# A change to a kernel

A Trainium2 kernel in raw Bass. Each change is traced through the code before it is run; then its result is given, and at the end why.

## The inputs

From the reference program:

~~~python
kernel_name = 'mk_recurrent_d2_jaxref_r4_040c70'
~~~

The reference program's inputs, by name, type and shape:

~~~text
L0_attn_x: float32 [1, 2048, 512]
L0_attn_Wk: float32 [512, 512]
L0_attn_Wv: float32 [512, 512]
L0_attn_Wr: float32 [512, 512]
L0_attn_Wo: float32 [512, 512]
L0_attn_tm_k: float32 [1, 1, 512]
L0_attn_tm_v: float32 [1, 1, 512]
L0_attn_tm_r: float32 [1, 1, 512]
L0_attn_time_decay: float32 [512]
L0_attn_time_first: float32 [512]
L0_attn_ln_g: float32 [512]
L0_attn_ln_b: float32 [512]
L0_ffn_gate_w: float32 [2, 512]
L0_ffn_w_gate: float32 [2, 2048, 512]
L0_ffn_w_up: float32 [2, 2048, 512]
L0_ffn_w_down: float32 [2, 512, 2048]
L1_attn_Wq_sem: float32 [512, 512]
L1_attn_Wk_sem: float32 [512, 128]
L1_attn_Wq_geo: float32 [512, 512]
L1_attn_Wk_geo: float32 [512, 128]
L1_attn_Wv: float32 [512, 256]
L1_attn_Wo: float32 [1024, 512]
L1_attn_logit_scale: float32 [16]
L1_ffn_shared_w1: float32 [2, 512, 352]
L1_ffn_shared_b1: float32 [2, 352]
L1_ffn_shared_w2: float32 [2, 352, 512]
L1_ffn_shared_b2: float32 [2, 512]
L1_ffn_routed_w1: float32 [16, 512, 352]
L1_ffn_routed_b1: float32 [16, 352]
L1_ffn_routed_w2: float32 [16, 352, 512]
L1_ffn_routed_b2: float32 [16, 512]
L1_ffn_centroids: float32 [16, 512]
L1_ffn_bias: float32 [16]
~~~

## The kernel

This version passes the check below. Parts that the changes do not touch are left out, as marked.

~~~python
from contextlib import ExitStack
import concourse.bass as bass
from concourse import mybir
F32 = mybir.dt.float32
F32R = mybir.dt.float32r
ALU = mybir.AluOpType
ACT = mybir.ActivationFunctionType
AX = mybir.AxisListType
P = 128
D = 512
KC = D // P
T = 2048
NT = T // P
TB = 4
BLK = T // TB
TPB = BLK // P
WCOLS = 3072
H, HKV, DV = 16, 4, 64
# ... lines 19 to 23 left out
class Pools:
# ... lines 25 to 27 left out
    def sb(self, name, shape, dt=F32):
        return self.ctx.enter_context(self.nc.sbuf_tensor(f"{self.tag}_{name}", shape, dt))
    def ps(self, name, shape, dt=F32):
        return self.ctx.enter_context(self.nc.psum_tensor(f"{self.tag}_ps_{name}", shape, dt))
    def sem(self, name):
        self.sems.append(self.nc.alloc_semaphore(f"{self.tag}_{name}"))
        return self.sems[-1]
# ... lines 35 to 37 left out
class Chain:
    def __init__(self, eng, sem, base=0):
        self.eng, self.sem, self.n = eng, sem, base
    def __call__(self, ins):
        self.n = self.n + 1
        ins.then_inc(self.sem, 1)
        self.eng.wait_ge(self.sem, self.n)
def shared_experts_stage(nc, A, router, keep, xnT_dram, rows_dram, base_dram):
# ... lines 46 to 48 left out
    with ExitStack() as ctx:
# ... lines 50 to 74 left out
        def _(sp):
            env.sync(sp)
            for b in range(TB):
                tiles = slice(TPB * b, TPB * b + TPB)
                for s in (HI, LO):
                    sp.dma_start(f32(xn[s][:, tiles]).rearrange("p t c n -> p t (c n)"),
                                 xnT_dram[s, tiles, :, :].rearrange("t p n -> p t n")).then_inc(s_parts[b], 16)
# ... lines 82 to 102 left out
        def _(act):
# ... lines 104 to 108 left out
            for k in range(G * TB):
# ... lines 110 to 112 left out
                for f in range(FC):
# ... lines 114 to 116 left out
                    nc.scalar.activation(h32[f][:], hb[f][:], ACT.Relu, bias=b1[:, f, g:g + 1]).then_inc(s_h32, 1)
# ... lines 118 to 181 left out
def logits_tensor(nc, pe, moving, wt, s_wt, yb, lgT, s_lgT, ident, E, ps, s_lg, s_parts=None):
    pe.wait_ge(s_wt, 1)
    for b in range(TB):
# ... lines 185 to 190 left out
        last.then_inc(s_lg, 1)
    pe.wait_ge(s_lgT, TB)
    for t in range(NT):
        last = nc.tensor.transpose(ps[:, t, :], lgT[t // TPB][:, t % TPB * P:(t % TPB + 1) * P], ident[0:E, 0:E])
    last.then_inc(s_lg, 1)
# ... lines 196 to 198 left out
RBLOCKS = (4, 2, 1, 1)
RB = len(RBLOCKS) + 1
RG = 16
RW = KC * 2 * P + D
def front_stage(nc, A, keep, xT_dram, xs_dram):
    E = 2
# ... lines 205 to 211 stand in the diff
        of_case = consts[:, P + 2 * NT + RP + 1:]
        ones = a.sb("ones", [P, P])
        eps = a.sb("eps", [P, 1])
        stats = a.sb("stats", [P, NT, 6])
# ... lines 216 to 242 stand in the diff
        s_var = a.sem("var_ready")
        s_std = a.sem("std_ready")
        s_rstd = a.sem("rstd_ready")
        s_xn = a.sem("xn_ready")
# ... lines 247 to 255 stand in the diff
        s_pos = a.sem("places_ready")
        s_scat = a.sem("rows_scattered")
        block = ctx.enter_context(nc.Block())
        y = keep.y
        def tiles(b):
            return slice(TPB * b, TPB * b + TPB)
        @block.sync
# ... lines 263 to 274 stand in the diff
                cols = slice(b * BLK, (b + 1) * BLK)
                sp.dma_start(xT_dram[:, :, cols], whole[:, :, cols]).then_inc(s_out, 16)
            sp.wait_ge(s_out, 16 * TB)
        @block.gpsimd
        def _(pool):
            for b in range(TB - 1):
                pool.wait_ge(s_pos, b + 1)
                for t in range(TPB * b, TPB * b + TPB):
# ... lines 283 to 289 stand in the diff
            nc.vector.memset(eps[:], 1e-5).then_inc(s_set, 1)
            nc.vector.memset(ones[:], 1.0).then_inc(s_set, 1)
            nc.vector.memset(cum[:, 0:1], 0.0).then_inc(s_set, 1)
            def statistics(b):
                if b:
                    dve.wait_ge(s_x[b], 16)
                for t in range(TPB * b, TPB * b + TPB):
                    if b == 0:
                        dve.wait_ge(s_x0[t], 16)
                    nc.vector.bn_stats(stats[:, t, :], y[:, t, :]).then_inc(s_st, 1)
            def aggregate(b):
# ... lines 301 to 404 stand in the diff
                pe.wait_ge(s_xn, t + 1)
                if t >= 4:
                    pe.wait_ge(s_wh, t - 3)
# ... lines 408 to 447 stand in the diff
    DOWN = KC * GU
    PR = 2 * P
    QR = 4 * P
    BLOCK_OF = [b for b, size in enumerate(RBLOCKS) for _ in range(size)] + [RB - 1]
    FIRST_OF = [BLOCK_OF.index(b) for b in range(RB)]
# ... lines 453 to 456 left out
    def tiles(n):
        return RT * (n // NI) + START[n % NI]
    def sums(n):
        return (2 * NI - 1) * (n // NI) + 2 * (n % NI)
    with ExitStack() as ctx:
# ... lines 462 to 464 left out
        y = keep.rows
        ident = a.sb("ident", [P, P])
        raw = [a.sb(f"raw{i}", [P, RW]) for i in range(2)]
# ... lines 468 to 473 stand in the diff
        yb = [a.ps(f"y{i}", [P, D]) for i in range(2)]
        hp = a.ps("h32", [P, QR])
        turned = a.ps("x", [P, KC, P])
# ... lines 477 to 483 left out
        s_whi = a.sem("w_hi_ready")
        s_w = a.sem("w_ready")
        s_hid = a.sem("hidden_summed")
# ... lines 487 to 492 stand in the diff
        s_yadd = a.sem("y_added")
        s_scat = a.sem("rows_scattered")
        s_out = a.sem("y_stored")
        block = ctx.enter_context(nc.Block())
# ... lines 497 to 503 left out
        def walk(i, first, step):
# ... lines 505 to 515 left out
        def _(sp):
            expert, row = {}, {}
            def row_at(b):
                if b not in row:
                    row[b] = sp.value_load(keep.table[0:1, RB - 1 + b:RB + b], min_val=0,
                                           max_val=PR * (RP - RBLOCKS[b]))
                return row[b]
            def single_at():
                if RB not in row:
                    row[RB] = sp.value_load(keep.table[0:1, 2 * RB - 1:2 * RB], min_val=0, max_val=T - P)
                return row[RB]
            def expert_at(b):
                if b not in expert:
                    at = b if b < RB - 1 else 2 * RB - 2
                    expert[b] = sp.value_load(keep.table[0:1, at:at + 1], min_val=0, max_val=1)
                return expert[b]
            def rows_of(dram, t):
                b = BLOCK_OF[t // 2]
                if b == RB - 1:
                    return dram[bass.ds(single_at(), P), :] if dram is xs_dram else dram[t * P:(t + 1) * P, :]
                return dram[bass.ds(row_at(b) + (t - 2 * FIRST_OF[b]) * P, P), :]
# ... lines 537 to 541 left out
            def load_w(f):
                g, b = f // RB, f % RB
                src = w_dram[bass.ds(expert_at(b) + 2 * g, 1), :, :].rearrange("g p n -> p (g n)")
                if f >= 2:
                    sp.wait_ge(s_w, f - 1)
# ... lines 547 to 562 stand in the diff
            load_w(4)
            for t in range(8, RT):
                load_x(t)
            for f in range(RB, RB * RG):
                load_w(f)
# ... lines 568 to 572 left out
        def _(pool):
            def fill(i, m, *_):
                b = m % RB
                pool.wait_ge(s_whi, 2 * RB * i + m + 1)
                nc.gpsimd.tensor_tensor(w[b][LO][:], raw[m % 2][:], f32(w[b][HI][:]), ALU.subtract).then_inc(s_w, 1)
            for t in range(NT - TPB, NT):
                nc.gpsimd.indirect_dma_start(
                    out=xs_dram, out_offset=bass.IndirectOffsetOnAxis(ap=keep.place[:, t:t + 1], axis=0),
                    in_=y[:, t, :], in_offset=None).then_inc(s_scat, 16)
            pool.wait_ge(s_w, RB - 2)
            def body(i, first, last):
                for j in range(2):
                    for u in range(NI):
                        filled(i, j, u, last, fill)
            pairs(pool, body)
        @block.scalar
        def _(act):
            def fill(i, m, fresh):
                b = m % RB
                act.wait_ge(s_raw[m % 2], 16 * RB * i + 16 * (m // 2 + 1))
                if not fresh:
                    used = FIRST_OF[b] + (RBLOCKS[b] if b < RB - 1 else 1)
                    act.wait_ge(s_y, 2 * RT * i + RT * (m // RB - 1) + min(2 * used, RT))
                nc.scalar.copy(w[b][HI][:], raw[m % 2][:]).then_inc(s_whi, 1)
# ... lines 597 to 606 stand in the diff
                    act.wait_ge(s_hid, 2 * (2 * NI - 1) * i + sums(n) + 1)
                    if not isinstance(k, int) or k >= 2:
# ... lines 609 to 616 left out
                    if not isinstance(k, int) or k >= 2:
                        act.wait_ge(s_y, 2 * RT * i + tiles(n - 1))
# ... lines 619 to 622 left out
                    filled(i, j, u, last, fill)
                walk(i, first, step)
            pairs(act, body)
        @block.vector
        def _(dve):
            def x_low(t):
                dve.wait_ge(s_xhi, t + 1)
# ... lines 630 to 640 stand in the diff
                    dve.wait_ge(s_y, 2 * RT * i + g + 1)
                    if fresh:
# ... lines 643 to 645 left out
            def body(i, first, last):
                def step(k, n, j, u, start, entering):
                    cols = slice(0, ITEMS[u] * P)
                    prior = [] if start else list(range(ITEMS[(u - 1) % NI]))
                    ahead, behind = prior[:(len(prior) + 1) // 2], prior[(len(prior) + 1) // 2:]
                    fresh = first and n <= NI
# ... lines 652 to 683 left out
        def _(pe):
# ... lines 685 to 724 left out
            def body(i, first, last):
                def step(k, n, j, u, start, entering):
                    prior = [] if start else list(range(ITEMS[(u - 1) % NI]))
                    ahead, behind = prior[:(len(prior) + 1) // 2], prior[(len(prior) + 1) // 2:]
# ... lines 729 to 733 left out
                    if START[u] // 2 in FIRST_OF:
                        pe.wait_ge(s_w, 2 * RB * i + RB * j + ITEM_BLOCK[u] + 1)
# ... lines 736 to 755 left out
def time_mix_stage(nc, A, keep, xT_dram, ys_dram, x1_dram, rows_dram, xnT_dram):
# ... lines 757 to 760 left out
    with ExitStack() as ctx:
# ... lines 762 to 767 left out
        E = [a.sb(f"e{i}", [P, 4, BLK]) for i in range(2)]
# ... lines 769 to 775 left out
        rstd = a.sb("rstd", [P, BLK])
# ... lines 777 to 781 left out
        mv = a.sb("mv", [P, TPB, nc.vector.BN_AGGR_DIM])
# ... lines 783 to 790 left out
        eps = a.sb("eps", [P, 1])
        one = a.sb("one", [P, 1])
# ... lines 793 to 800 left out
        s_set = a.sem("constants_set")
# ... lines 802 to 836 left out
        s_gd = a.sem("last_half_gated")
# ... lines 838 to 951 left out
        def _(pool):
            pool.wait_ge(s_set, 5)
# ... lines 954 to 980 left out
            def gather(j):
# ... lines 982 to 984 left out
                nc.gpsimd.indirect_dma_start(
                    out=g[t][:], out_offset=None, in_=ys_dram,
                    in_offset=bass.IndirectOffsetOnAxis(ap=keep.pos[:, j:j + 1], axis=0)).then_inc(s_g[t], 16)
# ... lines 988 to 1025 left out
        def _(dve):
            nc.vector.memset(mean_w[:], 1.0 / D).then_inc(s_set, 1)
            nc.vector.memset(eps[:], 1e-5).then_inc(s_set, 1)
            nc.vector.memset(one[:], 1.0).then_inc(s_set, 1)
            nc.vector.memset(state[:, :, :, 0:1], 0.0).then_inc(s_set, 1)
            nc.vector.memset(x[:, :, 0:1], 0.0).then_inc(s_set, 1)
            dve.wait_ge(s_set, 5)
            nc.vector.memset(state[:, PP, :, 0:1], -1e38).then_inc(s_set, 1)
# ... lines 1034 to 1047 left out
            def peak(s):
                b, c = s // KC, s % KC
                pp = state[:, PP, c, :]
                if s == 0:
                    dve.wait_ge(s_set, 6)
# ... lines 1053 to 1078 left out
            def divide(s):
                b, c = s // KC, s % KC
                dve.wait_ge(s_den, s + 1)
                nc.vector.reciprocal(den[s % 2][:], den[s % 2][:]).then_inc(s_rc, 1)
# ... lines 1083 to 1087 left out
            def centre(b):
                dve.wait_ge(s_mean, b + 1)
                for h in range(2):
                    cs = slice(2 * h, 2 * h + 2)
                    nc.vector.tensor_tensor(wkv[b % 2][:, cs], wkv[b % 2][:, cs],
                                            mq[:].unsqueeze(1).to_broadcast([P, 2, BLK]), ALU.subtract).then_inc(s_ctr, 1)
            def norm(b):
                dve.wait_ge(s_std, b + 1)
                nc.vector.reciprocal(rstd[:], rstd[:]).then_inc(s_rs, 1)
                dve.wait_ge(s_rs, b + 1)
                for h in range(2):
                    cs = slice(2 * h, 2 * h + 2)
                    dve.wait_ge(s_sq, 2 * b + h + 1)
                    nc.vector.tensor_tensor(wkv[b % 2][:, cs], wkv[b % 2][:, cs],
                                            rstd[:].unsqueeze(1).to_broadcast([P, 2, BLK]), ALU.mult).then_inc(s_nrm, 1)
# ... lines 1103 to 1107 left out
            def moments(j):
# ... lines 1109 to 1113 left out
                nc.vector.bn_aggr(mv[:, t, :], stats[:, t, :]).then_inc(s_ag, 1)
            def invert(k):
                pair = slice(k % 2 * 2, k % 2 * 2 + 2)
                dve.wait_ge(s_sd, k + 1)
                nc.vector.reciprocal(istd[:, pair], istd[:, pair]).then_inc(s_is, 1)
# ... lines 1119 to 1125 left out
            def low(j):
# ... lines 1127 to 1233 left out
        def _(act):
# ... lines 1235 to 1251 left out
            def gates(b, pair):
# ... lines 1253 to 1265 left out
            def std(b):
                act.wait_ge(s_var, b + 1)
                need(act, s_nrm, 2 * b)
                nc.scalar.activation(rstd[:], mq[:], ACT.Sqrt, bias=eps[:]).then_inc(s_std, 1)
            def affine(b):
                for c in range(KC):
                    act.wait_ge(s_nrm, 2 * b + c // 2 + 1)
                    nc.scalar.activation(wkv[b % 2][:, c, :], wkv[b % 2][:, c, :], ACT.Identity,
                                         bias=half_gb[:, 1, c:c + 1], scale=half_gb[:, 0, c:c + 1]).then_inc(s_aff, 1)
# ... lines 1275 to 1332 left out
        def _(pe):
# ... lines 1334 to 1360 left out
            def gates(b, pair):
# ... lines 1362 to 1398 left out
            def turn(j):
                if j == 0:
                    pe.wait_ge(s_id, 16)
                pe.wait_ge(s_y, j + 1)
                need(pe, s_lo, j if j < LAST else j - 3 if j >= LAST + 4 else 0)
                out = turned(j)[:].rearrange("p (c n) -> p c n", n=P) if j >= LAST else tx[:]
                for c in range(KC):
                    last = nc.tensor.transpose(out[:, c, :], y[j % 2][:, c * P:(c + 1) * P], ident[:])
                last.then_inc(s_t, 1)
# ... lines 1408 to 1451 left out
def top4_router(nc, A, keep):
    E, TOP = 16, 4
    def router(a, yb):
# ... lines 1455 to 1458 left out
        bias = a.sb("bias", [P, E])
        lower = a.sb("lower", [P, E, E])
        consts = a.sb("consts", [P, P + 2 * NT + 16 + MU + 2 * MS])
        tri, ids, keep_on = consts[:, 0:P], consts[:, P:P + NT], consts[:, P + NT:P + 2 * NT]
        at = P + 2 * NT
        starts, unit_no = consts[:, at:at + 16], consts[:, at + 16:at + 16 + MU]
        single_no, over_no = consts[:, at + 16 + MU:at + 16 + MU + MS], consts[:, at + 16 + MU + MS:]
        ones = a.sb("ones", [P, P])
        sc = a.sb("scores", [P, NT, E])
        rank = a.sb("rank", [P, NT, E])
        sel = a.sb("sel", [P, NT, E])
        red = a.sb("red", [P, NT])
        gt = a.sb("greater", [P, 4, E * E])
        eq = a.sb("equal", [P, 4, E * E])
        tiles = a.sb("tiles", [P, E])
# ... lines 1474 to 1479 left out
        counts = a.ps("counts", [P, 2, NT, E])
        ps = yb[0][:, 0:NT * E].rearrange("p (t e) -> p t e", e=E)
        s_in = a.sem("router_loaded")
        s_c = a.sem("router_chain")
        s_cen = a.sem("centroids_ready")
        s_lg = a.sem("logits_summed")
# ... lines 1486 to 1491 left out
        total, cum = (m[:, 0:E * NT].rearrange("p (e t) -> p e t", t=NT) for m in flat)
# ... lines 1493 to 1503 left out
        link = Chain(nc.vector, s_c)
# ... lines 1505 to 1550 left out
        def places(dve):
            link(nc.vector.tensor_tensor(place, counts[:, 0], cum.rearrange("p e t -> p t e"), ALU.add))
            link(nc.vector.tensor_tensor(prod, place, ends[:].unsqueeze(1).to_broadcast([P, NT, E]), ALU.is_ge))
            link(nc.vector.tensor_tensor(prod, prod, jump[:].unsqueeze(1).to_broadcast([P, NT, E]), ALU.mult))
            link(nc.vector.tensor_tensor(place, place, prod, ALU.add))
            for s in range(TOP):
                link(nc.vector.tensor_scalar(mine, rank[:], float(s), None, ALU.is_equal))
                link(nc.vector.tensor_tensor(prod, mine, place, ALU.mult))
                link(nc.vector.tensor_reduce(keep.row4[:, s, :], prod, AX.X, ALU.add))
# ... lines 1560 to 1595 left out
        def logits(pe, b, s_part):
            if b == 0:
                pe.wait_ge(s_cen, 1)
            pe.wait_ge(s_part, 32)
            for c in range(KC):
                for n, (p, q) in enumerate(PASSES):
                    last = nc.tensor.matmul(yb[b][0:E, :], cen[p][:, c, :], keep.xn[q][:, TPB * b:TPB * b + TPB, c, :],
                                            start=(c == 0 and n == 0), stop=(c == KC - 1 and n == 2))
            last.then_inc(s_lg, 1)
        def turn(pe):
            pe.wait_ge(s_lgT, TB)
            for t in range(NT):
                last = nc.tensor.transpose(ps[:, t, :], lgT[t // TPB][:, t % TPB * P:(t % TPB + 1) * P], ident[0:E, 0:E])
            last.then_inc(s_lg, 1)
# ... lines 1610 to 1617 left out
        env.logits, env.turn, env.tensor_step = logits, turn, tensor_step
# ... lines 1619 to 1622 left out
MP, MS = 31, 17
# ... lines 1624 to 1889 left out
def kv_tiles(nc, ctx, keep):
    def pair(name, shape):
        return [ctx.enter_context(nc.sbuf_tensor(f"{name}{'hl'[s]}", shape, F32R, side="right")) for s in (HI, LO)]
    keep.kbd = pair("kbd", [P, HKV, 2, 32])
    keep.kwin = pair("kwin", [P, HKV, 2, WIN])
    keep.vbd = pair("vbd", [P, HKV, 2, 2, DV])
    keep.vwin = pair("vwin", [P, 2, HKV, 3, DV])
    keep.kq = pair("kq", [P, 2, HKV, 4, 32])
def raw_tiles(nc, ctx, keep):
    keep.raw_o = ctx.enter_context(nc.sbuf_tensor("raw_o", [P, KC * 2 * D], F32, side="right"))
    keep.raw_q = ctx.enter_context(nc.sbuf_tensor("raw_q", [P, KC, 2 * D], F32, side="right"))
def folded_tiles(nc, ctx, keep):
    keep.vw = ctx.enter_context(nc.sbuf_tensor("folded_v", [P, 2, HKV, D], F32R, side="right"))
    keep.mq = ctx.enter_context(nc.sbuf_tensor("folded_q", [P, 2, KC, D], F32R, side="right"))
    keep.wqg = [ctx.enter_context(nc.sbuf_tensor(f"wq_geo{'hl'[s]}", [P, KC, D], F32R, side="right")) for s in (HI, LO)]
# ... lines 1905 to 1920 left out
        sel = a.sb("sel", [P, 2, HKV, P], F32R)
        bK = [a.ps(f"k{i}", [P, BLK]) for i in range(2)]
        bX = [a.ps(f"kx{i}", [P, BLK]) for i in range(2)]
        bS = a.ps("sem", [P, WIN + 32])
# ... lines 1925 to 1946 left out
        s_c = a.sem("bar_chain")
# ... lines 1948 to 1970 left out
        s_pre = a.sem("window_weights_loaded")
# ... lines 1972 to 2197 left out
def window_stage(nc, A, keep, xnT_dram, last_dram):
    PAIRS, W0 = 8, NT - 2
    with ExitStack() as ctx:
# ... lines 2201 to 2213 left out
        scale = a.sb("scale", [P, D])
# ... lines 2215 to 2322 left out
        def _(act):
# ... lines 2324 to 2357 left out
            def exps(u):
# ... lines 2359 to 2361 left out
                for h in range(4):
                    nc.scalar.activation(sw[u % 2][:, h, :], qb[u % 2][:, h // 2, h % 2 * WIN:(h % 2 + 1) * WIN], ACT.Exp,
                                         bias=negm[u % 2][:, h:h + 1]).then_inc(s_we, 1)
                act.wait_ge(s_pps, u + 1)
                nc.scalar.activation(pp[u % 2][:], pp[u % 2][:], ACT.Exp).then_inc(s_ppe, 1)
            def probs(u):
                act.wait_ge(s_inv, u + 1)
                for h in range(2):
                    nc.scalar.activation(sw[u % 2][:, h, :], sw[u % 2][:, h, :], ACT.Copy,
                                         scale=winv[u % 2][:, h:h + 1]).then_inc(s_pa, 1)
# ... lines 2372 to 2397 left out
        def _(dve):
# ... lines 2399 to 2461 left out
            def shift(u):
                g, i = u // 2, u % 2
                dve.wait_ge(s_ws, u + 1)
                nc.vector.tensor_reduce(mw[:], qb[u % 2][:].rearrange("p c (h k) -> p (c h) k", k=WIN), AX.X, ALU.max)\
                  .then_inc(s_mw, 1)
                dve.wait_ge(s_mw, u + 1)
                dve.wait_ge(s_npm, 4)
                if u >= 2:
                    dve.wait_ge(s_we, 4 * (u - 1))
                nc.vector.scalar_tensor_tensor(negm[u % 2][:], mw[:], -1.0, npm[i][:, 4 * g:4 * g + 4],
                                               ALU.mult, ALU.min).then_inc(s_negm, 1)
                dve.wait_ge(s_negm, u + 1)
                if u >= 2:
                    dve.wait_ge(s_ppt, u - 1)
                nc.vector.tensor_tensor(pp[u % 2][:], psw[i][:, 4 * g:4 * g + 4, :],
                                        negm[u % 2][:].unsqueeze(2).to_broadcast([P, 4, 32]), ALU.add).then_inc(s_pps, 1)
# ... lines 2478 to 2519 left out
        def _(pe):
# ... lines 2521 to 2595 left out
            def turn(u):
                if u:
                    pe.wait_ge(s_plo, 3 * u)
                else:
                    pe.wait_ge(s_psw, 2)
                for x in range(2):
                    if x == 0:
                        pe.wait_ge(s_pa, 2 * u + 2)
                    else:
                        pe.wait_ge(s_pb, u + 1)
                    for h in range(2):
                        for kt in range(2):
                            last = nc.tensor.transpose(xb[x][:, 2 * h + kt, :], sw[u % 2][:, 2 * x + h, kt * P:(kt + 1) * P],
                                                       ident[:])
                    last.then_inc(s_pt, 1)
                pe.wait_ge(s_ppp, u + 1)
                nc.tensor.transpose(tb[:, 0:P], pp[u % 2][:].rearrange("p h k -> p (h k)"), ident[:]).then_inc(s_ppt, 1)
# ... lines 2613 to 2645 left out
def attention_stage(nc, A, keep, xnT_dram, base_dram, ys_dram, x1_dram, last_dram, out_dram):
    NR, TOP, NX = NT - 2, 4, 3
    ORDER = [NT - 2, NT - 1] + list(range(NR))
    with ExitStack() as ctx:
# ... lines 2650 to 2691 left out
        s_exp = a.sem("exponentials")
# ... lines 2693 to 2776 left out
        def _(act):
# ... lines 2778 to 2780 left out
            for n in range(NT + 1):
                if 0 <= n - 2 < NR:
                    act.wait_ge(s_sub, n - 1)
                    nc.scalar.activation(p[:], p[:], ACT.Exp).then_inc(s_exp, 1)
                if n >= 1:
# ... lines 2786 to 2789 left out
                    nc.scalar.activation(th[:], z[k % 2][:], ACT.Tanh, scale=0.5).then_inc(s_th, 1)
# ... lines 2791 to 2803 left out
        def _(dve):
            def shift(i):
                dve.wait_ge(s_sc, i + 1)
                src = sb_[i % 2][:]
                if i == 0:
                    nc.vector.tensor_tensor(p[:], src, mmul[:].unsqueeze(1).to_broadcast([P, H, 32]), ALU.mult)\
                      .then_inc(s_m0, 1)
                    dve.wait_ge(s_m0, 1)
                    nc.vector.tensor_tensor(p[:], p[:], madd_raw[:, 0, :].unsqueeze(1).to_broadcast([P, H, 32]), ALU.add)\
                      .then_inc(s_m0, 1)
                    dve.wait_ge(s_m0, 2)
                    src = p[:]
                nc.vector.tensor_reduce(mx[:], src, AX.X, ALU.max).then_inc(s_max, 1)
                dve.wait_ge(s_max, i + 1)
                if i:
                    dve.wait_ge(s_tp, i)
                nc.vector.tensor_tensor(p[:], src, mx[:].unsqueeze(2).to_broadcast([P, H, 32]), ALU.subtract)\
                  .then_inc(s_sub, 1)
            def probs(i):
                dve.wait_ge(s_exp, i + 1)
# ... lines 2824 to 2827 left out
                nc.vector.tensor_reduce(inv[:], p[:], AX.X, ALU.add).then_inc(s_sum, 1)
                dve.wait_ge(s_sum, i + 1)
                nc.vector.reciprocal(inv[:], inv[:]).then_inc(s_inv, 1)
# ... lines 2831 to 2958 left out
def program(nc, A, out):
    with ExitStack() as ctx:
        def scratch(name, shape=(T, D)):
            return nc.dram_tensor(name, shape, F32, kind="Internal").ap()
        x1, xT = scratch("x1"), scratch("xT", (P, KC, T))
        xnT, base, xn_rows = scratch("xnT", (2, NT, P, KC * P)), scratch("base"), scratch("xn_rows")
        keep = Keep()
        def parts(c, tag, shape):
            return [c.enter_context(nc.sbuf_tensor(f"{tag}{'hl'[s]}", shape, F32R)) for s in (HI, LO)]
        xs, ys = scratch("xs"), scratch("ys", (RT * P, D))
        keep.sums = ctx.enter_context(nc.sbuf_tensor("xn_sums", [P, KC, 2 * NT], F32))
        with ExitStack() as c0:
            keep.pos = c0.enter_context(nc.sbuf_tensor("pos", [P, NT], mybir.dt.uint32))
            keep.top = c0.enter_context(nc.sbuf_tensor("top", [P, NT], F32))
            keep.table = c0.enter_context(nc.sbuf_tensor("table", [P, 2 * RB], mybir.dt.int32))
# ... lines 2974 to 2979 stand in the diff
            front_stage(nc, A, keep, xT, xs)
            routed_ffn_stage(nc, A["ffn_w"], xs, ys, A["ident"], keep)
            c_rows.close()
            time_mix_stage(nc, A, keep, xT, ys, x1, xn_rows, xnT)
        ys1, last = scratch("ys1", (MG * P, D)), scratch("last", (2 * P, D))
        with ExitStack() as c:
            keep.pos4 = c.enter_context(nc.sbuf_tensor("pos4", [P, 4, NT], mybir.dt.uint32))
            keep.row4 = c.enter_context(nc.sbuf_tensor("row4", [P, 4, NT], F32))
            keep.idx = c.enter_context(nc.sbuf_tensor("token_list", [P, MG], mybir.dt.uint32))
            keep.gate4 = c.enter_context(nc.sbuf_tensor("gate4", [P, 4, NT], F32))
            keep.ids = c.enter_context(nc.sbuf_tensor("ids", [P, NT], F32))
            keep.expert = c.enter_context(nc.sbuf_tensor("expert", [P, MU], mybir.dt.int32))
# ... lines 2992 to 3004 left out
def kernel(**inp):
# ... lines 3006 to 3009 left out
    arrays, A = {}, {}
    def give(name, a):
        a = np.ascontiguousarray(a)
        arrays["in_" + name] = a
        A[name] = nc.dram_tensor("in_" + name, a.shape, mybir.dt.from_np(a.dtype), kind="ExternalInput").ap()
    def chunks(wt, cols):
        k, m = wt.shape
        return wt.reshape(k // P, P, m // cols, cols).transpose(2, 1, 0, 3)
# ... lines 3018 to 3024 stand in the diff
    give("ffn_w", np.concatenate([gu, dn], axis=3).transpose(0, 2, 1, 3).reshape(2 * RG, P, RW))
    p_, t_ = np.arange(P, dtype=np.float32)[:, None], np.arange(NT, dtype=np.float32)[None, :]
    expert_of, row_of = [], []
    for n in range(RP + 1):
        left, first, second = n, 0, n
        for size in RBLOCKS:
            mine = left >= size
            expert_of.append(0 if mine else 1)
            row_of.append(2 * P * (first if mine else second))
            if mine:
                left, first = left - size, first + size
            else:
                second = second + size
# ... lines 3038 to 3071 left out
    wks, wkg, wv = (inp["L1_attn_" + n].reshape(KC, P, -1) for n in ("Wk_sem", "Wk_geo", "Wv"))
    swapped = wkg.reshape(KC, P, HKV, 2, 16)[:, :, :, ::-1].reshape(KC, P, HKV * 32)
    give("att_kv", np.concatenate([wks, wkg, swapped, wv], axis=2).transpose(1, 0, 2))
    give("att_q", np.concatenate([inp["L1_attn_Wq_" + n].reshape(KC, P, -1) for n in ("sem", "geo")], axis=2)
         .transpose(1, 0, 2))
    give("att_o", inp["L1_attn_Wo"].reshape(8, P, D).transpose(1, 0, 2).reshape(P, 4, 2 * D))
    give("att_qT", inp["L1_attn_Wq_sem"].T.reshape(HKV, P, D).transpose(1, 0, 2))
# ... lines 3079 to 3085 left out
    S = np.concatenate([-sin, sin] * HKV)
    give("att_krope", np.stack([C, S], axis=1).reshape(P, 2, TB, BLK).transpose(2, 0, 1, 3))
    give("att_qrope", np.stack([cos, -sin, sin]).reshape(3, 16, NT, P).transpose(3, 2, 0, 1))
    sel = np.zeros((P, 2, HKV, P), f4)
# ... lines 3090 to 3106 left out
~~~

## The check

Each version is built for the chip and then run in the instruction-level simulator with its race detector on. The run must end, and the outputs must be finite and agree with the reference within bounds. A version can fail by a data race, a semaphore race, a deadlock, NaN or inf, wrong values, a read of memory that it has not written, or a refusal by the build. The simulator fills memory that was never written with NaN and refuses most reads of bytes that still belong to an earlier tile. The race detector takes semaphore waits and drains, with what follows from them, as order. Queue order serves between TensorE's matmuls and transposes, except in the row-tile case below; on another engine it does not order a compute instruction's write after an earlier compute instruction's read, whatever the distance. It also counts as data races, when nothing orders them, two engines on one PSUM bank and 32-partition quadrant, reads included; two matmuls from different row tiles of one tiling mode into one bank and quadrant; and two Pool instructions in which different Q7 cores both read or both write the same 16 partitions, the cores being counted from each operand's start partition. A wait on an engine's compute instruction covers its earlier compute instructions. Most reads of SBUF or PSUM bytes last written under another tensor's name are refused, padding included.

## Change 1, to the kernel above

~~~diff
--- before.py
+++ after.py
@@ -205,7 +205,8 @@
     with ExitStack() as ctx:
         a = Pools(nc, ctx, "front")
         ident = a.sb("ident", [P, P])
-        gw = a.sb("gate_w", [P, KC, E])
+        gates = a.sb("gates", [1, E, D])
+        gdiff = a.sb("gate_diff", [1, D])
         consts = a.sb("consts", [P, P + 2 * NT + (2 * RB - 1) * (RP + 1)])
         tri, behind, start = consts[:, 0:P], consts[:, P:P + NT], consts[:, P + NT:P + 2 * NT]
         case_no = consts[:, P + 2 * NT:P + 2 * NT + RP + 1]
@@ -216,27 +217,31 @@
         mv = a.sb("mv", [P, NT, 2])
         rstd = a.sb("rstd", [P, NT])
         whole = a.sb("whole", [P, KC, T])
-        lg = a.sb("logits", [P, NT, E])
-        red = a.sb("red", [P, NT])
-        pr = a.sb("probs", [P, NT, E])
+        terms = [a.sb(f"terms{i}", [P, D]) for i in range(2)]
+        lg = a.sb("logits", [P, NT])
+        shift = a.sb("shift", [P, NT])
         sel = a.sb("sel", [P, NT])
+        preset = a.sb("preset", [P, 1])
+        offset = a.sb("offset", [P, NT])
         cum = a.sb("cum", [P, NT + 1])
         back = a.sb("back", [P, NT])
         count0 = a.sb("count0", [P, 1])
         tiles0 = a.sb("tiles0", [P, 1])
-        paired = a.sb("paired", [P, 1])
         other = a.sb("other", [P, NT])
-        low = a.sb("low", [P, NT])
         table = a.sb("table", [P, 2 * RB])
         cases = a.sb("cases", [P, RP + 1])
         choice = a.sb("choice", [P, 2 * RB - 2, RP + 1])
         banks = [a.ps(f"xT{i}", [P, KC, P]) for i in range(4)]
-        lp = [a.ps(f"logits{i}", [P, TPB, E]) for i in range(2)]
-        cp = [a.ps(f"count{i}", [P, TPB + 1]) for i in range(2)]
+        gd = a.ps("gate_rows", [P, D])
+        counts2 = [a.ps(f"counts{i}", [P, TPB + 1]) for i in range(2)]
+        cp_all = counts2[(TB - 1) % 2][:, TPB:TPB + 1]
         s_x0 = [a.sem(f"x_tile_loaded{t}") for t in range(TPB)]
         s_x = [a.sem(f"x_block_loaded{b}") for b in range(TB)]
         s_id = a.sem("ident_loaded")
-        s_gw = a.sem("gate_w_loaded")
+        s_gw = a.sem("gates_loaded")
+        s_gd = a.sem("gate_diff_ready")
+        s_gr = a.sem("gate_rows_ready")
+        s_dot = a.sem("logits_summed")
         s_con = a.sem("consts_loaded")
         s_set = a.sem("constants_set")
         s_st = a.sem("stats_step")
@@ -247,9 +252,9 @@
         s_tr = a.sem("transposed")
         s_wh = a.sem("whole_ready")
         s_out = a.sem("whole_stored")
-        s_lg = a.sem("logits_summed")
         s_c = a.sem("chain")
         s_sh = a.sem("shifted")
+        s_pre = a.sem("root_table_loaded")
         s_exp = a.sem("exponentials")
         s_cum = a.sem("choices_ready")
         s_cnt = a.sem("counted")
@@ -263,12 +268,12 @@
         def _(sp):
             for t in range(TPB):
                 sp.dma_start(y[:, t, :], A["x"][t * P:(t + 1) * P, :]).then_inc(s_x0[t], 16)
+            sp.dma_start(gates[:], A["ffn_gr"]).then_inc(s_gw, 16)
             sp.dma_start(ident[:], A["ident"]).then_inc(s_id, 16)
             for b in range(1, TB):
                 sp.dma_start(y[:, tiles(b), :], A["x"][b * BLK:(b + 1) * BLK, :].rearrange("(t p) d -> p t d", p=P))\
                   .then_inc(s_x[b], 16)
                 if b == 1:
-                    sp.dma_start(gw[:], A["ffn_gw"]).then_inc(s_gw, 16)
                     sp.dma_start(consts[:], A["route_consts"]).then_inc(s_con, 16)
             for b in range(TB):
                 sp.wait_ge(s_wh, TPB * b + TPB)
@@ -283,7 +288,7 @@
                     nc.gpsimd.indirect_dma_start(
                         out=xs_dram, out_offset=bass.IndirectOffsetOnAxis(ap=keep.place[:, t:t + 1], axis=0),
                         in_=y[:, t, :], in_offset=None).then_inc(s_scat, 16)
-            pool.wait_ge(s_scat, 16 * TPB * (TB - 1))
+            pool.wait_ge(s_scat, 16 * (NT - TPB))
         @block.vector
         def _(dve):
             link = Chain(dve, s_c)
@@ -301,104 +306,113 @@
                 for t in range(TPB * b, TPB * b + TPB):
                     dve.wait_ge(s_st, t + 1)
                     nc.vector.bn_aggr(mv[:, t, :], stats[:, t, :]).then_inc(s_var, 1)
-            def normalize(b):
+            def scale(b):
                 dve.wait_ge(s_std, b + 1)
-                nc.vector.reciprocal(rstd[:, tiles(b)], rstd[:, tiles(b)]).then_inc(s_rstd, 1)
-                dve.wait_ge(s_rstd, b + 1)
-                for t in range(TPB * b, TPB * b + TPB):
-                    nc.vector.tensor_scalar(y[:, t, :], y[:, t, :], mv[:, t, 0:1], rstd[:, t:t + 1],
-                                            ALU.subtract, ALU.mult).then_inc(s_xn, 1)
-            def shift(b):
-                dve.wait_ge(s_lg, b + 1)
-                link(nc.vector.tensor_reduce(red[:, tiles(b)], lp[b % 2][:], AX.X, ALU.max))
-                nc.vector.tensor_tensor(lg[:, tiles(b)], lp[b % 2][:],
-                                        red[:, tiles(b)].unsqueeze(2).to_broadcast([P, TPB, E]),
-                                        ALU.subtract).then_inc(s_sh, 1)
+                link(nc.vector.reciprocal(rstd[:, tiles(b)], rstd[:, tiles(b)]))
+                nc.vector.scalar_tensor_tensor(offset[:, tiles(b)], mv[:, tiles(b), 0], -1.0, rstd[:, tiles(b)],
+                                               ALU.mult, ALU.mult).then_inc(s_rstd, 1)
+            def gate_difference():
+                dve.wait_ge(s_gw, 16)
+                nc.vector.tensor_tensor(gdiff[:], gates[:, 0, :], gates[:, 1, :], ALU.subtract).then_inc(s_gd, 1)
+            def logits(first, last):
+                for t in range(first, last):
+                    dve.wait_ge(s_xn, t + 1)
+                    if t >= 2:
+                        dve.wait_ge(s_dot, t - 1)
+                    nc.vector.scalar_tensor_tensor(terms[t % 2][:], y[:, t, :], 1.0, gd[:], ALU.mult, ALU.mult,
+                                                   accum_out=lg[:, t:t + 1]).then_inc(s_dot, 1)
             def choose(b):
-                dve.wait_ge(s_exp, b + 1)
-                link(nc.vector.tensor_reduce(red[:, tiles(b)], lg[:, tiles(b)], AX.X, ALU.add))
-                link(nc.vector.reciprocal(red[:, tiles(b)], red[:, tiles(b)]))
-                link(nc.vector.tensor_tensor(pr[:, tiles(b)], lg[:, tiles(b)],
-                                             red[:, tiles(b)].unsqueeze(2).to_broadcast([P, TPB, E]), ALU.mult))
-                link(nc.vector.tensor_tensor(sel[:, tiles(b)], pr[:, tiles(b), 0], pr[:, tiles(b), 1], ALU.is_ge))
-                if b == 0:
-                    dve.wait_ge(s_set, 3)
-                nc.vector.tensor_tensor_scan(cum[:, TPB * b + 1:TPB * b + TPB + 1], ones[:, 0:TPB], sel[:, tiles(b)],
-                                             cum[:, TPB * b:TPB * b + 1], ALU.mult, ALU.add).then_inc(s_cum, 1)
-                nc.vector.tensor_tensor(keep.second[:, tiles(b)], pr[:, tiles(b), 1], pr[:, tiles(b), 0], ALU.is_gt)\
-                  .then_inc(s_c, 1)
-                link.n = link.n + 1
-                if b == 0:
-                    dve.wait_ge(s_con, 16)
-                dve.wait_ge(s_c, link.n)
+                dve.wait_ge(s_dot, TPB * b + TPB)
+                link(nc.vector.tensor_scalar(sel[:, tiles(b)], lg[:, tiles(b)], 0.0, None, ALU.is_ge))
+                first = TPB * b
+                nc.vector.tensor_tensor_scan(cum[:, first + 1:first + TPB + 1], ones[:, 0:TPB], sel[:, tiles(b)],
+                                             cum[:, first:first + 1], ALU.mult, ALU.add).then_inc(s_cum, 1)
+                link(nc.vector.tensor_scalar(keep.second[:, tiles(b)], sel[:, tiles(b)], 0.0, None, ALU.is_equal))
+                link(nc.vector.tensor_tensor(back[:, tiles(b)], keep.second[:, tiles(b)], behind[:, tiles(b)], ALU.mult))
                 dve.wait_ge(s_cum, b + 1)
-                link(nc.vector.tensor_tensor(back[:, tiles(b)], keep.second[:, tiles(b)], behind[:, tiles(b)], ALU.mult))
             def places(b):
                 dve.wait_ge(s_cnt, b + 1)
-                link(nc.vector.scalar_tensor_tensor(keep.spot[:, tiles(b)], cp[b % 2][:, 0:TPB], -1.0, back[:, tiles(b)],
-                                                    ALU.add, ALU.add))
+                link(nc.vector.scalar_tensor_tensor(keep.spot[:, tiles(b)], counts2[b % 2][:, 0:TPB], -1.0,
+                                                    back[:, tiles(b)], ALU.add, ALU.add))
                 nc.vector.tensor_copy(keep.place[:, tiles(b)], keep.spot[:, tiles(b)]).then_inc(s_pos, 1)
+            dve.wait_ge(s_set, 3)
             statistics(0)
             aggregate(0)
-            normalize(0)
-            for b in range(1, TB):
+            gate_difference()
+            scale(0)
+            dve.wait_ge(s_gr, 1)
+            logits(0, TPB)
+            dve.wait_ge(s_con, 16)
+            choose(0)
+            statistics(1)
+            aggregate(1)
+            places(0)
+            scale(1)
+            for b in range(2, TB):
                 statistics(b)
                 aggregate(b)
-                if b >= 2:
-                    choose(b - 2)
-                normalize(b)
-                if b >= 2:
+                if b > 2:
                     places(b - 2)
-                shift(b - 1)
-            choose(TB - 2)
+                logits(TPB * b - TPB, TPB * b - TPB // 2)
+                scale(b)
+                logits(TPB * b - TPB // 2, TPB * b)
+                choose(b - 1)
+            logits(NT - TPB, NT - TPB // 2)
             places(TB - 2)
-            shift(TB - 1)
+            logits(NT - TPB // 2, NT)
             choose(TB - 1)
+            nc.vector.scalar_tensor_tensor(shift[:], lg[:], -1.0, lg[:], ALU.mult, ALU.min).then_inc(s_sh, 1)
             places(TB - 1)
             dve.wait_ge(s_pos, TB)
-            link(nc.vector.tensor_copy(count0[:], cp[(TB - 1) % 2][:, TPB:TPB + 1]))
+            link(nc.vector.tensor_copy(count0[:], cp_all))
             link(nc.vector.tensor_tensor(other[:], count0[:].to_broadcast([P, NT]), start, ALU.is_gt))
             link(nc.vector.tensor_reduce(tiles0[:], other[:], AX.X, ALU.add))
             link(nc.vector.tensor_tensor(cases[:], case_no, tiles0[:].to_broadcast([P, RP + 1]), ALU.is_equal))
             link(nc.vector.tensor_tensor(choice[:], of_case.rearrange("p (e n) -> p e n", n=RP + 1),
                                          cases[:].unsqueeze(1).to_broadcast([P, 2 * RB - 2, RP + 1]), ALU.mult))
             link(nc.vector.tensor_reduce(table[:, 0:2 * RB - 2], choice[:], AX.X, ALU.add))
-            link(nc.vector.tensor_scalar(paired[:], tiles0[:], float(2 * P), None, ALU.mult))
+            link(nc.vector.tensor_scalar(keep.paired[:], tiles0[:], float(2 * P), None, ALU.mult))
             one = table[:, 2 * RB - 2:2 * RB - 1]
             at = table[:, 2 * RB - 1:2 * RB]
-            link(nc.vector.tensor_tensor(one, paired[:], count0[:], ALU.is_ge))
-            link(nc.vector.scalar_tensor_tensor(at, one, -float(P), paired[:], ALU.mult, ALU.add))
+            link(nc.vector.tensor_tensor(one, keep.paired[:], count0[:], ALU.is_ge))
+            link(nc.vector.scalar_tensor_tensor(at, one, -float(P), keep.paired[:], ALU.mult, ALU.add))
             link(nc.vector.tensor_scalar(at, at, 0.0, None, ALU.max))
             link(nc.vector.tensor_copy(keep.table[:], table[:]))
-            link(nc.vector.tensor_reduce(keep.top[:], pr[:], AX.X, ALU.max))
-            link(nc.vector.tensor_tensor(low[:], paired[:].to_broadcast([P, NT]), keep.spot[:], ALU.is_gt))
-            link(nc.vector.tensor_tensor(low[:], low[:], keep.second[:], ALU.is_equal))
-            link(nc.vector.tensor_scalar(other[:], at.to_broadcast([P, NT]), -1.0, float(T), ALU.mult, ALU.add))
-            link(nc.vector.tensor_tensor(low[:], low[:], other[:], ALU.mult))
-            link(nc.vector.tensor_tensor(low[:], low[:], keep.spot[:], ALU.add))
-            link(nc.vector.tensor_copy(keep.pos[:], low[:]))
+            link(nc.vector.tensor_scalar(keep.turnback[:], at, -1.0, float(T), ALU.mult, ALU.add))
+            dve.wait_ge(s_exp, 1)
+            link(nc.vector.tensor_scalar(keep.top[:], keep.top[:], 1.0, None, ALU.add))
+            link(nc.vector.reciprocal(keep.top[:], keep.top[:]))
         @block.scalar
         def _(act):
             def std(b):
                 act.wait_ge(s_var, TPB * b + TPB)
                 nc.scalar.activation(rstd[:, tiles(b)], mv[:, tiles(b), 1], ACT.Sqrt, bias=eps[:]).then_inc(s_std, 1)
+            def normalize(b):
+                act.wait_ge(s_rstd, b + 1)
+                for t in range(TPB * b, TPB * b + TPB):
+                    nc.scalar.activation(y[:, t, :], y[:, t, :], ACT.Identity, bias=offset[:, t:t + 1],
+                                         scale=rstd[:, t:t + 1]).then_inc(s_xn, 1)
             def copies(first, last):
                 for t in range(first, last):
                     act.wait_ge(s_tr, t + 1)
                     nc.scalar.copy(whole[:, :, t * P:(t + 1) * P], banks[t % 4][:]).then_inc(s_wh, 1)
-            def exponential(b):
-                act.wait_ge(s_sh, b + 1)
-                nc.scalar.activation(lg[:, tiles(b)], lg[:, tiles(b)], ACT.Exp).then_inc(s_exp, 1)
             act.wait_ge(s_set, 1)
+            nc.scalar.activation(preset[:], eps[:], ACT.Sqrt).then_inc(s_pre, 1)
             std(0)
-            for b in range(TB):
-                copies(TPB * b, TPB * b + 2)
-                if b + 1 < TB:
-                    std(b + 1)
-                copies(TPB * b + 2, TPB * b + TPB)
-                if b:
-                    exponential(b - 1)
-            exponential(TB - 1)
+            normalize(0)
+            copies(0, 4)
+            std(1)
+            normalize(1)
+            copies(4, 5)
+            std(2)
+            copies(5, 8)
+            normalize(2)
+            copies(8, 10)
+            std(3)
+            normalize(3)
+            copies(10, 16)
+            act.wait_ge(s_sh, 1)
+            nc.scalar.activation(keep.top[:], shift[:], ACT.Exp).then_inc(s_exp, 1)
         @block.tensor
         def _(pe):
             def turn(t):
@@ -408,40 +422,29 @@
                 for c in range(KC):
                     last = nc.tensor.transpose(banks[t % 4][:, c, :], y[:, t, c * P:(c + 1) * P], ident[:])
                 last.then_inc(s_tr, 1)
-            def logits(t):
-                b = t // TPB
-                pe.wait_ge(s_wh, t + 1)
-                if t % TPB == 0 and b >= 2:
-                    pe.wait_ge(s_sh, b - 1)
-                for c in range(KC):
-                    last = nc.tensor.matmul(lp[b % 2][:, t % TPB, :], whole[:, c, t * P:(t + 1) * P], gw[:, c, :],
-                                            start=(c == 0), stop=(c == KC - 1))
-                if t % TPB == TPB - 1:
-                    last.then_inc(s_lg, 1)
             def counts(b):
                 pe.wait_ge(s_cum, b + 1)
                 if b >= 2:
                     pe.wait_ge(s_pos, b - 1)
-                nc.tensor.matmul(cp[b % 2][:, 0:TPB], tri, sel[:, tiles(b)], start=True, stop=False)
-                last = nc.tensor.matmul(cp[b % 2][:, 0:TPB], ones[:], cum[:, TPB * b + 1:TPB * b + TPB + 1],
-                                        start=False, stop=True)
+                cp = counts2[b % 2][:, 0:TPB]
+                nc.tensor.matmul(cp, tri, sel[:, tiles(b)], start=True, stop=False)
+                last = nc.tensor.matmul(cp, ones[:], cum[:, TPB * b + 1:TPB * b + TPB + 1], start=False, stop=True)
                 if b == TB - 1:
-                    last = nc.tensor.matmul(cp[b % 2][:, TPB:TPB + 1], ones[:], cum[:, NT:NT + 1], start=True, stop=True)
+                    last = nc.tensor.matmul(cp_all, ones[:], cum[:, NT:NT + 1], start=True, stop=True)
                 last.then_inc(s_cnt, 1)
+            pe.wait_ge(s_set, 3)
+            pe.wait_ge(s_gd, 1)
+            nc.tensor.matmul(gd[:], ones[0:1, :], gdiff[:], start=True, stop=True).then_inc(s_gr, 1)
             pe.wait_ge(s_id, 16)
-            for b in range(TB):
-                if b == 2:
-                    pe.wait_ge(s_con, 16)
-                if b >= 2:
-                    counts(b - 2)
-                for t in range(TPB * b, TPB * b + TPB):
-                    turn(t)
-                    if t == 1:
-                        pe.wait_ge(s_gw, 16)
-                    if t % TPB:
-                        logits(t - 1)
-                logits(TPB * b + TPB - 1)
-            counts(TB - 2)
+            pe.wait_ge(s_con, 16)
+            for t in range(NT):
+                turn(t)
+                if t == 3:
+                    counts(0)
+                if t == 9:
+                    counts(1)
+                if t == 13:
+                    counts(2)
             counts(TB - 1)
 def routed_ffn_stage(nc, w_dram, xs_dram, ys_dram, ident_dram, keep):
     GU = 2 * P
@@ -468,6 +471,7 @@
         w = [[a.sb(f"w{b}{'hl'[s]}", [P, RW], F32R) for s in (HI, LO)] for b in range(RB)]
         sil = [a.sb(f"silu{i}", [P, QR]) for i in range(2)]
         single = a.sb("h32_single", [P, P])
+        low = a.sb("low", [P, NT])
         hT = [[a.sb(f"hT{i}{'hl'[s]}", [P, QR], F32R) for s in (HI, LO)] for i in range(2)]
         gb = [a.ps(f"gate{i}", [P, QR]) for i in range(2)]
         ub = [a.ps(f"up{i}", [P, QR]) for i in range(2)]
@@ -487,6 +491,7 @@
         s_sil = a.sem("silu_ready")
         s_h32 = a.sem("h32_ready")
         s_T = a.sem("single_transposed")
+        s_low = a.sem("gather_rows")
         s_hhi = a.sem("h_hi_ready")
         s_h = a.sem("h_ready")
         s_y = a.sem("y_summed")
@@ -547,16 +552,13 @@
                 sp.dma_start(raw[f % 2][:], src).then_inc(s_raw[f % 2], 16)
             sp.dma_start(ident[:], ident_dram).then_inc(s_id, 16)
             load_w(0)
-            load_w(1)
-            load_w(2)
-            for b in range(RB):
-                expert_at(b)
-                if b < RB - 1:
-                    row_at(b)
-            single_at()
+            row_at(0)
+            expert_at(1)
             sp.wait_ge(s_scat, 16 * TPB)
             for t in range(4):
                 load_x(t)
+            load_w(1)
+            load_w(2)
             load_w(3)
             for t in range(4, 8):
                 load_x(t)
@@ -597,10 +599,11 @@
             def x_high(t):
                 act.wait_ge(s_xt, t + 1)
                 nc.scalar.copy(xs[HI][:, :, t * P:(t + 1) * P], bank_of(t)).then_inc(s_xhi, 1)
-            for m in range(RB - 2):
-                fill(0, m, True)
+            fill(0, 0, True)
             for t in range(ITEMS[0]):
                 x_high(t)
+            for m in range(1, RB - 2):
+                fill(0, m, True)
             def body(i, first, last):
                 def step(k, n, j, u, start, entering):
                     cols = slice(0, ITEMS[u] * P)
@@ -630,11 +633,20 @@
                 cols = slice(t * P, (t + 1) * P)
                 nc.vector.tensor_tensor(xs[LO][:, :, cols], bank_of(t), f32(xs[HI][:, :, cols]),
                                         ALU.subtract).then_inc(s_x, 1)
-            for m in range(RB - 2):
+            def first_low(m):
                 dve.wait_ge(s_whi, m + 1)
                 nc.vector.tensor_tensor(w[m][LO][:], raw[m % 2][:], f32(w[m][HI][:]), ALU.subtract).then_inc(s_w, 1)
+            link = Chain(dve, s_low)
+            link(nc.vector.tensor_tensor(low[:], keep.paired[:].to_broadcast([P, NT]), keep.spot[:], ALU.is_gt))
+            link(nc.vector.tensor_tensor(low[:], low[:], keep.second[:], ALU.is_equal))
+            link(nc.vector.tensor_scalar(low[:], low[:], keep.turnback[:], None, ALU.mult))
+            link(nc.vector.tensor_tensor(low[:], low[:], keep.spot[:], ALU.add))
+            link(nc.vector.tensor_copy(keep.pos[:], low[:]))
+            first_low(0)
             for t in range(ITEMS[0]):
                 x_low(t)
+            for m in range(1, RB - 2):
+                first_low(m)
             def add(i, n, parts, fresh):
                 for tt in parts:
                     g, t = tiles(n) + tt, START[n % NI] + tt
@@ -2974,6 +2986,8 @@
             keep.place = c0.enter_context(nc.sbuf_tensor("place", [P, NT], mybir.dt.uint32))
             keep.spot = c0.enter_context(nc.sbuf_tensor("spot", [P, NT], F32))
             keep.second = c0.enter_context(nc.sbuf_tensor("second", [P, NT], F32))
+            keep.paired = c0.enter_context(nc.sbuf_tensor("paired", [P, 1], F32))
+            keep.turnback = c0.enter_context(nc.sbuf_tensor("turnback", [P, 1], F32))
             c_rows = c0.enter_context(ExitStack())
             keep.rows = c_rows.enter_context(nc.sbuf_tensor("rows0", [P, RT, D], F32))
             keep.y = keep.rows[:, 0:NT, :]
@@ -3018,7 +3032,7 @@
     inp = {n: np.asarray(v) for n, v in inp.items()}
     give("x", inp["L0_attn_x"].reshape(T, D))
     give("ident", np.eye(P, dtype=np.float32))
-    give("ffn_gw", inp["L0_ffn_gate_w"].T.reshape(KC, P, 2).transpose(1, 0, 2))
+    give("ffn_gr", inp["L0_ffn_gate_w"].reshape(1, 2, D))
     gate, up, down = (inp["L0_ffn_w_" + n] for n in ("gate", "up", "down"))
     gu = np.stack([gate, up], axis=1).reshape(2, 2, RG, P, KC, P).transpose(2, 5, 0, 4, 1, 3).reshape(RG, P, 2, KC * 2 * P)
     dn = down.transpose(0, 2, 1).reshape(2, RG, P, D).transpose(1, 2, 0, 3)
~~~

### Trace

1. The hunks in diff order.
   - Front tiles: `gw` becomes `gates` [1,2,512] and `gdiff` [1,512].
   - `terms`, `shift`, `preset` and `offset` are added, and `lg` becomes [P,16]. `red`, `pr`, `paired` and `low` go.
   - PSUM: `lp` and `cp` become `gd` [P,512] and `counts2`.
   - Semaphores `s_gd`, `s_gr`, `s_dot`, `s_pre` are added and `s_lg` goes.
   - SP loads `ffn_gr`. The Pool wait is rewritten.
   - VectorE: new `scale`, `gate_difference`, `logits`, `choose` and call order.
   - ScalarE: normalization and one final Exp. TensorE: `gd` matmul, turns, counts.
   - Expert stage: `low`, `s_low`, `keep.pos`; load and fill orders change.
   - `program` adds `keep.paired` and `keep.turnback`. The host gives `ffn_gr`.

2. PSUM. Four `banks` of 4*128*4 = 2048 bytes take four banks and `gd` takes 512*4 = 2048, one bank. The two `counts2` tiles bring it to seven of eight. Could the small tiles share a bank and collide? `counts(1)` waits `s_cum` 2, from `choose(1)`, which follows `places(0)` on VectorE. `counts(2)` needs `choose(2)`, after `places(1)`. `counts(3)` needs `choose(3)`, after `places(2)`. TensorE writes are ordered behind VectorE reads even then.

3. Gate row. SP loads `gates` and increments `s_gw` by 16; VectorE waits 16 and writes `gdiff` on partition 0, both inputs starting in quadrant 0. TensorE waits `s_set` 3 and `s_gd` 1, then multiplies `ones[0:1, :]` (K=1, M=128) by `gdiff` (N=512) with `start=True, stop=True`. One output of 512 fp32 fits one bank, and each partition receives w0-w1. VectorE waits `s_gr` 1 before its first read, and nothing writes `gd` again.

4. Normalization. `scale(b)` waits `s_std` b+1; `link` waits out the reciprocal; offset = (mean * -1) * rstd, incrementing `s_rstd`. ScalarE waits `s_rstd` b+1 and computes rstd*y + offset, equal to (y-mean)*rstd. Do the in-place writes race with `bn_stats`? `aggregate` waited each `s_st`, and `s_rstd` follows it, so the reads have ended. `[P,1]` bias and scale operands are legal for Identity.

5. Dot products. At t=0: wait `s_xn` 1, write `terms[0]` and `lg[:, 0:1]`. At t=2: wait `s_dot` 1, so t=0 has released `terms[0]`. At t=15: wait `s_xn` 16 and `s_dot` 14, so t=13 has released `terms[1]`. Only one input is in PSUM, as the Trainium skill requires of VectorE. Does `accum_out` add along the row? The Trainium skill says that some VectorE ops write out an accumulator but not which reduction this form uses; the sum is the evident meaning, and a small doubt remains.

6. Choices. `choose(b)` waits `s_dot` 4b+4: 4, 8, 12, 16. `sel` is lg >= 0, the same as p0 >= p1, and `keep.second` is its complement. The scan reads `ones` and `cum[:, 0:1]` after `dve.wait_ge(s_set, 3)`; later carries are covered by the closing `s_cum` wait. `behind` follows `s_con` 16. TensorE's read of `sel` is covered because `link` finished `sel` before the scan that increments `s_cum`. Every `s_c` increment now goes through `link`, so the chain count stays true.

7. Counts and places. `counts(2)` waits `s_pos` 1 and `counts(3)` waits 2, so each reused tile has been read. The extra matmul into `cp_all` uses `start=True` after the group in that bank has finished; it clears bits, not data. `places(b)` waits `s_cnt` b+1 and adds -1 and `back`. Pool waits `s_pos` b+1, and VectorE had already waited the `s_xn` of those rows, so the scatter's read of `y` is ordered. 16*(16-4) = 192 equals the old 16*4*3.

8. Can the new orders deadlock?
   - `places(0)` needs `counts(0)`, after `turn(3)`; turns 0 to 3 need only `s_xn` 4, and `choose(0)` came earlier.
   - `scale(1)` needs `std(1)`, after copies 0 to 3, which need turns 0 to 3.
   - `scale(2)` needs copy 4, so `turn(4)`: `s_xn` 5 from `normalize(1)`, whose `s_rstd` 2 is already given.
   - `places(1)` needs `counts(1)` after `turn(9)`, hence `normalize(2)`, given by `scale(2)`; `s_wh` 6 comes from copies 0 to 5.
   - `scale(3)` needs copies 8 and 9, which follow turns 8 and 9; `s_var` 16 is already given.
   - `places(2)` needs `turn(13)`: `s_xn` 14 after `scale(3)`, and `s_wh` 10 from copies through 9.
   - `places(3)` needs `turn(15)`: `s_wh` 12, from copies 10 and 11, already possible.
   No cycle closes.

9. The top probability. `shift` = min(-lg, lg) = -|lg|, read after `s_dot` 16. ScalarE waits `s_sh` 1 and writes `keep.top`; VectorE waits `s_exp` 1, then linked add and reciprocal give 1/(1+exp(-|lg|)), the larger of two softmax values. It is finite, the exponent never being positive. `preset` is written and never read; its source `eps` is covered by `s_set` 1, from the first of three in-order VectorE memsets.

10. Routing carried over. `keep.paired` and `keep.turnback` are written in front by `link` and read in the expert stage under the same names. `turnback` = T - at after the max, as the old `other` was. The chain on `s_low` gives (paired > spot) == second, times turnback, plus spot, into `keep.pos`: the old formula. The gather using it is in a later stage. The new `low` tile is written before it is read.

11. Expert preamble. SP issues `load_w(0)`, then x tiles 0 to 3, then `load_w(1)`; `load_w(2)` waits `s_w` 1, from `first_low(0)`, after ScalarE `fill(0, 0)`. `load_w(3)` waits `s_w` 2, from `first_low(1)`, after x_low of `ITEMS[0]` tiles. `QR = 4 * P` bounds that at four tiles, which were loaded earlier. The TensorE preamble is left out; any wait on `s_w` 1 there is still satisfiable. `load_w(4)` waits `s_w` 3, from `first_low(2)`. Pool begins its fills at `RB - 2` = 3, so `s_w` increments stay ordered. Lazy `row_at`, `expert_at` and `single_at` cache the same value loads.

12. Space. Front grows by about 4096 + 2048 + 4096 bytes, less small tiles, beside `whole` at 32 KiB and the kept rows; it is far from full. The expert stage gains one [P,16] tile and two [P,1] tiles, under 256 bytes.

13. Weighing. No fault was found. The riskiest new access is the VectorE read of `gd` with its accumulated column; `dve.wait_ge(s_gr, 1)` and `dve.wait_ge(s_dot, TPB * b + TPB)` close its order. What remains is the accumulator's reduction, and a rounding change at near-tied gates. The forecast is that it passes.

Verdict before the run: it passes the check (chance of passing: 82 in 100).

### Result

The version passed the check.

## Why change 1 passed

A near version failed with a data race:

~~~text
RaceCondition: Single-core race (core 0)
WRITE(front_terms) without proper synchronization with prior op WRITE(front_terms) which is DVE instruction #15, but this WRITE is only synchronized with DVE instructions through #14.
[cut]
~~~

From that version to this one:

~~~diff
--- before.py
+++ after.py
@@ -218,5 +218,5 @@
         rstd = a.sb("rstd", [P, NT])
         whole = a.sb("whole", [P, KC, T])
-        terms = a.sb("terms", [P, D])
+        terms = [a.sb(f"terms{i}", [P, D]) for i in range(2)]
         lg = a.sb("logits", [P, NT])
         shift = a.sb("shift", [P, NT])
@@ -318,5 +318,7 @@
                 for t in range(first, last):
                     dve.wait_ge(s_xn, t + 1)
-                    nc.vector.scalar_tensor_tensor(terms[:], y[:, t, :], 1.0, gd[:], ALU.mult, ALU.mult,
+                    if t >= 2:
+                        dve.wait_ge(s_dot, t - 1)
+                    nc.vector.scalar_tensor_tensor(terms[t % 2][:], y[:, t, :], 1.0, gd[:], ALU.mult, ALU.mult,
                                                    accum_out=lg[:, t:t + 1]).then_inc(s_dot, 1)
             def choose(b):
~~~

The likeliest place to break is the throwaway product that each gate logit writes beside its accumulated column. The `logits` loop issues sixteen `scalar_tensor_tensor` instructions on VectorE, one per tile, and only `accum_out=lg[:, t:t + 1]` is wanted; the full product still lands in a scratch tile.

The near version wrote every product to one `terms` tile, with only `dve.wait_ge(s_xn, t + 1)` in front, and `s_xn` comes from ScalarE. The message names that pair of writes: a write of `front_terms` follows the write by DVE instruction #15, while the writer is ordered only through #14. The checker did not take VectorE's own queue as order between the two writes, although nothing reads the bytes.

Here `terms[t % 2]` alternates two tiles, and `if t >= 2: dve.wait_ge(s_dot, t - 1)` waits for t-1 increments, so tiles 0 to t-2 have finished, the last user of the same slot among them. At t = 2 the wait is for 1; at t = 15 it is for 14, which covers t = 13 in `terms[1]`. The tile just before, t-1, may still run, but it writes the other slot. The rule, that two compute writes to the same bytes by one engine other than TensorE need a wait or an explicit drain between them, comes from the message and the check's description.

On a chip. No chip run of this version is shown, and a pass in the simulator leaves that open.

The trace in hindsight. Step 5 decided it: it recounted the `s_dot` wait at t = 2 and t = 15 and tied each to the slot it frees. The pass settles its doubt about `accum_out`: the row sum agrees with the reference within the bounds, and the rounding doubt at near-tied gates closes for the tested inputs.

One false step: step 12 says the expert stage gains "one [P,16] tile and two [P,1] tiles"; that stage gains only `low`, the two [P,1] tiles being made in `program`.

Step 13 ranks the `gd` read first and names the wait on `s_dot` in `choose`; the wait that mattered is the one inside `logits`.

Step 11 rested partly on the TensorE preamble that is left out.

To carry over. When a VectorE loop writes a discarded full-size output only to obtain `accum_out`, check that output as any other write: each reuse of its tile needs a wait that covers the earlier write of the same slot, or an explicit drain between the two.
